# Reordering of the sync and GpSimd programs across batches, with the split of `g` moved later on ScalarE and VectorE

A Trainium2 kernel in raw Bass, reviewed for correctness before it was run.

## The reference

~~~python
import numpy as np
import jax
import jax.numpy as jnp
def _softmax(x, axis=-1):
    return jax.nn.softmax(x, axis=axis)
def _gelu(x):
    return jax.nn.gelu(x, approximate=True)
def _silu(x):
    return jax.nn.silu(x)
def _sigmoid(x):
    return jax.nn.sigmoid(x)
def _layernorm(x, axis=-1, eps=1e-05):
    m = jnp.mean(x, axis=axis, keepdims=True)
    v = jnp.var(x, axis=axis, keepdims=True)
    return (x - m) / jnp.sqrt(v + eps)
def _scatter_add(tgt, idx, src, axis=0):
    return tgt.at[idx].add(src)
def _segment_sum(src, seg, n):
    return jax.ops.segment_sum(src, seg, n)
kernel_name = 'mk_adj_resnorm_d2_adj_r2_a6e598'
def setup_inputs(seed: int=0):
    np.random.seed(seed)
    _w = jnp.asarray
    def _rec_inputs():
        import jax
        import jax.numpy as jnp
        _gk = jax.random.key(seed)
        x = -0.0003929 + 0.9999 * jax.random.normal(jax.random.fold_in(_gk, 1), (8, 1024, 128), jnp.float32)
        _w = (1.0 + jnp.arange(1024, dtype=jnp.float32)) ** (-0.5)
        _w = _w / _w.mean()
        _pij = jnp.clip(0.015625 * _w[:, None] * _w[None, :], 0.0, 1.0)
        _a = jax.random.uniform(jax.random.fold_in(_gk, 2), (8, 1024, 1024)) < _pij
        _af = _a.astype(jnp.float32)
        adj = _af
        return (x, adj)
    x, adj = _rec_inputs()
    def _L0_gnn_setup():
        import jax, jax.numpy as jnp
        import numpy as np
        NEG = 9000000000000000.0
        key = jax.random.key(seed)
        ks = jax.random.split(key, 7)
        B, N, DIN, H, DOUT = (128, 256, 128, 128, 128)
        x = jax.random.normal(ks[0], (B, N, DIN), dtype=jnp.float32)
        mask = (jax.random.uniform(ks[1], (B, N, N)) > 0.5).astype(jnp.float32)
        def lin(k, fan_in, fan_out):
            kw, kb = jax.random.split(k)
            bound = 1.0 / np.sqrt(fan_in)
            W = jax.random.uniform(kw, (fan_in, fan_out), minval=-bound, maxval=bound, dtype=jnp.float32)
            b = jax.random.uniform(kb, (fan_out,), minval=-bound, maxval=bound, dtype=jnp.float32)
            return (W, b)
        Wv, bv = lin(ks[2], DIN, H)
        Wk, bk = lin(ks[3], DIN, H)
        Wq, bq = lin(ks[4], DIN, H)
        Wo, bo = lin(ks[5], H, DOUT)
        return {'x': x, 'mask': mask, 'Wv': Wv, 'bv': bv, 'Wk': Wk, 'bk': bk, 'Wq': Wq, 'bq': bq, 'Wo': Wo, 'bo': bo}
    _L0_gnn_all = _L0_gnn_setup()
    _L0_gnn_in = {k: v for k, v in _L0_gnn_all.items() if k in ('Wv', 'bv', 'Wk', 'bk', 'Wq', 'bq', 'Wo', 'bo')}
    del _L0_gnn_all
    def _L1_gnn_setup():
        import jax, jax.numpy as jnp
        import numpy as np
        B, N, D = (2, 2048, 128)
        key = jax.random.key(seed)
        ks = jax.random.split(key, 6)
        return {'hidden': jax.random.normal(ks[0], (B, N, D), dtype=jnp.float32), 'mask': jax.random.uniform(ks[1], (B, N, N), dtype=jnp.float32), 'W_w': jax.random.normal(ks[2], (D, D), dtype=jnp.float32) * 0.05, 'W_b': jax.random.normal(ks[3], (D,), dtype=jnp.float32) * 0.05, 'a_w': jax.random.normal(ks[4], (2 * D,), dtype=jnp.float32) * 0.05, 'a_b': jax.random.normal(ks[5], (1,), dtype=jnp.float32) * 0.05}
    _L1_gnn_all = _L1_gnn_setup()
    _L1_gnn_in = {k: v for k, v in _L1_gnn_all.items() if k in ('W_w', 'W_b', 'a_w', 'a_b')}
    del _L1_gnn_all
    return {'x': x, 'adj': adj, 'L0_gnn_Wv': _L0_gnn_in['Wv'], 'L0_gnn_bv': _L0_gnn_in['bv'], 'L0_gnn_Wk': _L0_gnn_in['Wk'], 'L0_gnn_bk': _L0_gnn_in['bk'], 'L0_gnn_Wq': _L0_gnn_in['Wq'], 'L0_gnn_bq': _L0_gnn_in['bq'], 'L0_gnn_Wo': _L0_gnn_in['Wo'], 'L0_gnn_bo': _L0_gnn_in['bo'], 'L1_gnn_W_w': _L1_gnn_in['W_w'], 'L1_gnn_W_b': _L1_gnn_in['W_b'], 'L1_gnn_a_w': _L1_gnn_in['a_w'], 'L1_gnn_a_b': _L1_gnn_in['a_b']}
def reference(x, adj, L0_gnn_Wv, L0_gnn_bv, L0_gnn_Wk, L0_gnn_bk, L0_gnn_Wq, L0_gnn_bq, L0_gnn_Wo, L0_gnn_bo, L1_gnn_W_w, L1_gnn_W_b, L1_gnn_a_w, L1_gnn_a_b):
    import jax
    import jax.numpy as jnp
    def _L0_gnn_ref(x, mask, Wv, bv, Wk, bk, Wq, bq, Wo, bo):
        import jax, jax.numpy as jnp
        import numpy as np
        NEG = 9000000000000000.0
        v = jax.nn.relu(jnp.einsum('bnd,dh->bnh', x, Wv) + bv)
        q = jax.nn.relu(jnp.einsum('bnd,dh->bnh', x, Wq) + bq)
        k = jax.nn.relu(jnp.einsum('bnd,dh->bnh', x, Wk) + bk)
        scores = jnp.einsum('bnh,bmh->bnm', q, k)
        att = jax.nn.softmax(scores * mask - NEG * (1.0 - mask), axis=2)
        out = jnp.einsum('bnm,bmh->bnh', att, v)
        out = jax.nn.relu(jnp.einsum('bnh,ho->bno', out, Wo) + bo)
        return out
    def _L1_gnn_ref(hidden, mask, W_w, W_b, a_w, a_b):
        import jax, jax.numpy as jnp
        import numpy as np
        B, N, D = (2, 2048, 128)
        h = jnp.einsum('bnd,ed->bne', hidden, W_w) + W_b
        Dh = h.shape[-1]
        a1, a2 = (a_w[:Dh], a_w[Dh:])
        e = h @ a1
        f = h @ a2
        logits = e[:, :, None] + f[:, None, :] + a_b[0]
        u = mask * jnp.exp(logits)
        a = u / jnp.sum(u, axis=2, keepdims=True)
        h_prime = jnp.einsum('bnm,bmd->bnd', a, h)
        return h_prime
    x = _layernorm(x + _L0_gnn_ref(x, adj, L0_gnn_Wv, L0_gnn_bv, L0_gnn_Wk, L0_gnn_bk, L0_gnn_Wq, L0_gnn_bq, L0_gnn_Wo, L0_gnn_bo), axis=-1)
    x = _layernorm(x + _L1_gnn_ref(x, adj, L1_gnn_W_w, L1_gnn_W_b, L1_gnn_a_w, L1_gnn_a_b), axis=-1)
    return x
_drawn_inputs = setup_inputs
def setup_inputs(seed=0):
    import zlib
    import numpy as np
    out = dict(_drawn_inputs(seed))
    spreads = {}
    factors = {'L0_gnn_bv': 4.866, 'L0_gnn_bk': 8.0, 'L0_gnn_bq': 8.0}
    for name, (base, spread) in spreads.items():
        noise = np.random.default_rng([zlib.crc32(name.encode()), seed]).standard_normal(out[name].shape)
        drawn = base * np.exp(spread * noise) if base else spread * noise
        out[name] = jnp.asarray(drawn.astype(out[name].dtype))
    for name, factor in factors.items():
        out[name] = (out[name] * factor).astype(out[name].dtype)
    return out
~~~

## The kernel before

This version passed the check below.

~~~python
from contextlib import ExitStack
import concourse.bass as bass
from concourse import mybir
F32 = mybir.dt.float32
F32R = mybir.dt.float32r
BF16 = mybir.dt.bfloat16
ACT = mybir.ActivationFunctionType
ALU = mybir.AluOpType
AX_X = mybir.AxisListType.X
EPS = 1e-5
PENALTY = float(2 ** 53)
def resnorm_kernel(nc, x, adj, Wv, bv, Wk, bk, Wq, bq, Wo, bo, Ww, Wb, aw, ab, out):
    B, N, D = x.shape
    P = 128
    T = N // P
    HALF = N // 2
    TH = T // 2
    PAIR = 2 * P
    E1 = D + 2
    G1 = D + 1
    RING = 2
    LOADS = 12
    assert D == P and T == 8 and B % 2 == 0 and B >= 4
    with ExitStack() as ctx:
        def sb(name, shape, dt=F32):
            return ctx.enter_context(nc.sbuf_tensor(name, shape, dt))
        def psum(name):
            return ctx.enter_context(nc.psum_tensor(name, [P, 512], F32))
        def sem(name):
            return ctx.enter_context(nc.semaphore(name))
        adj_in = sb("adj_in", [P, RING, N])
        penalty = [sb(f"penalty{p}", [P, T, N], BF16) for p in range(2)]
        adj_t = sb("adj_t", [P, T, N], F32R)
        prob = [sb(f"prob{p}", [P, N]) for p in range(2)]
        prob_th = [sb(f"prob_th{p}", [P, T, PAIR], F32R) for p in range(2)]
        prob_tl = [sb(f"prob_tl{p}", [P, T, PAIR], F32R) for p in range(2)]
        qh, ql, kh, kl = (sb(n, [P, N], F32R) for n in ("qh", "ql", "kh", "kl"))
        qf = sb("qf", [P, N])
        kvf = sb("kvf", [P, N])
        xth, xtl = sb("xth", [P, N], F32R), sb("xtl", [P, N], F32R)
        vh, vl = sb("vh", [P, T, D], F32R), sb("vl", [P, T, D], F32R)
        avh, avl = sb("avh", [P, N], F32R), sb("avl", [P, N], F32R)
        x_in = [sb(f"x_in{p}", [P, T, D]) for p in range(2)]
        x1 = sb("x1", [P, T, D])
        h = sb("h", [P, T, E1])
        g = sb("g", [P, T, 2, G1], F32R)
        gs = sb("gs", [P, T, G1])
        out_sb = sb("out_sb", [P, T, D])
        ident = sb("ident", [P, P])
        ident16 = sb("ident16", [P, P], BF16)
        wqh, wql, wkh, wkl, wvh, wvl, woh, wol = (
            sb(n, [P, D], F32R) for n in ("wqh", "wql", "wkh", "wkl", "wvh", "wvl", "woh", "wol"))
        w1h, w1l = sb("w1h", [P, E1], F32R), sb("w1l", [P, E1], F32R)
        bv_row, bo_row, h_bias = sb("bv_row", [P, D]), sb("bo_row", [P, D]), sb("h_bias", [P, E1])
        cols = sb("cols", [P, 8])
        BQ, BK, A1, A2, WB, AB = range(6)
        neg_max = sb("neg_max", [P, T])
        row_sum = [sb(f"row_sum{p}", [P, T]) for p in range(2)]
        inv_sum = sb("inv_sum", [P, T])
        ef = sb("ef", [P, T, 2])
        den, inv_den, scale1 = (sb(n, [P, T]) for n in ("den", "inv_den", "scale1"))
        stat0, stat1 = sb("stat0", [P, T, 6]), sb("stat1", [P, T, 6])
        mv0, mv1 = sb("mv0", [P, T, 2]), sb("mv1", [P, T, 2])
        var0, var1, rstd0, rstd1 = (sb(n, [P, T]) for n in ("var0", "var1", "rstd0", "rstd1"))
        minus_half = sb("minus_half", [P, T])
        raw = [x1[:, j, :] for j in range(5)]
        w1f = gs[:, 0:2, :].rearrange("p a b -> p (a b)")[:, 0:E1]
        wb_wide = out_sb[:, 0, :]
        rhs1 = gs[:, 2:4, :].rearrange("p a b -> p (a b)")[:, 0:E1]
        s_ps = ctx.enter_context(nc.psum_tensor("s_ps", [P, 2, HALF], F32))
        pt_ps = [psum(f"pt_ps{k}") for k in range(2)]
        av_ps = psum("av_ps")
        m_ps = [psum(f"m_ps{k}") for k in range(2)]
        at_ps = psum("at_ps")
        at16 = at_ps[:, :].bitcast(BF16).rearrange("p (c n) -> p c n", n=P)
        w_in = sem("w_in")
        ident_ok, raw_ok, w_ok, set_full, set_ok = (sem(n) for n in ("ident_ok", "raw_ok", "w_ok", "set_full", "set_ok"))
        adj_arrived = [sem(f"adj_arrived{r}") for r in range(RING)]
        x_arrived = [sem(f"x_arrived{p}") for p in range(2)]
        out_free = sem("out_free")
        penalty_done = sem("penalty_done")
        adjt_full, adjt_done = sem("adjt_full"), sem("adjt_done")
        xt_full, xth_done, xtl_done = sem("xt_full"), sem("xth_done"), sem("xtl_done")
        q_full, q_evac, k_full, k_evac = (sem(n) for n in ("q_full", "q_evac", "k_full", "k_evac"))
        qh_done, ql_done, kh_done, kl_done = (sem(n) for n in ("qh_done", "ql_done", "kh_done", "kl_done"))
        v_full, v_evac, vh_done, vl_done = (sem(n) for n in ("v_full", "v_evac", "vh_done", "vl_done"))
        s_full, z_done, p_done = sem("s_full"), sem("z_done"), sem("p_done")
        pt_full, pth_done, ptl_done = sem("pt_full"), sem("pth_done"), sem("ptl_done")
        av_full, avh_done, avl_done = sem("av_full"), sem("avh_done"), sem("avl_done")
        inv_done = sem("inv_done")
        o_full, o_evac, y_done = (sem(n) for n in ("o_full", "o_evac", "y_done"))
        stat0_done, mv0_done, var0_done, rstd0_done, x1_done = (
            sem(n) for n in ("stat0_done", "mv0_done", "var0_done", "rstd0_done", "x1_done"))
        x1t_full, x1th_done, x1tl_done = sem("x1t_full"), sem("x1th_done"), sem("x1tl_done")
        h_full, h_evac = sem("h_full"), sem("h_evac")
        ef_done, g_done, gh_done, gl_done = (sem(n) for n in ("ef_done", "g_done", "gh_done", "gl_done"))
        agg_full, agg_done = sem("agg_full"), sem("agg_done")
        den_done, inv_den_done, scale1_done = (sem(n) for n in ("den_done", "inv_den_done", "scale1_done"))
        f_mul, f_add = sem("f_mul"), sem("f_add")
        stat1_done, mv1_done, var1_done, rstd1_done, centred, out_done = (
            sem(n) for n in ("stat1_done", "mv1_done", "var1_done", "rstd1_done", "centred", "out_done"))
        passed = sem("passed")
        x_dram = x.rearrange("b (t p) d -> b p t d", p=P)
        out_dram = out.rearrange("b (t p) d -> b p t d", p=P)
        adj_dram = adj.rearrange("b (t p) m -> b t p m", p=P)
        def batch(dram, b):
            return dram[bass.ds(b, 1)].squeeze(0)
        def is_first(b, i=0):
            return isinstance(b, int) and b == 0 and i == 0
        def half(ap, k):
            return ap[:, k * HALF:(k + 1) * HALF]
        def blk(ap, i):
            return ap[:, i * P:(i + 1) * P]
        def over(ap, n):
            return ap.unsqueeze(2).broadcast_to([P, ap.shape[1], n])
        def rows(ap, n):
            return ap.unsqueeze(1).broadcast_to([P, n, ap.shape[1]])
        def in_order(eng, head, rest, tail):
            head()
            rest(0, 0, False, True)
            with eng.Fori(0, (B - 2) // 2) as k:
                rest(2 * k + 1, 1, True, True)
                rest(2 * k + 2, 0, True, True)
            rest(B - 1, (B - 1) % 2, True, False)
            tail()
        def stand_alone(eng):
            eng.sem_inc(passed, 1)
        block = ctx.enter_context(nc.Block())
        @block.sync
        def _(sp):
            def load_x(b, p, prev):
                if prev:
                    sp.wait_ge(y_done, 2 * (b - 1))
                sp.dma_start(x_in[p][:, :, :], batch(x_dram, b)).then_inc(x_arrived[p], 16)
            def load_adj(b, i, first=False):
                if not first:
                    sp.wait_ge(penalty_done, T * b + i - RING + 1)
                sp.dma_start(adj_in[:, i % RING, :], batch(adj_dram, b)[i]).then_inc(adj_arrived[i % RING], 16)
            def store(b):
                sp.wait_ge(out_done, b + 1)
                sp.dma_start(batch(out_dram, b), out_sb[:, :, :]).then_inc(out_free, 16)
            def head():
                load_x(0, 0, False)
                weights = ((raw[0], Wq), (raw[1], Wk), (raw[2], Wv), (raw[3], Wo), (raw[4], Ww))
                for dst, src in weights:
                    sp.dma_start(dst, src).then_inc(w_in, 16)
                with nc.allow_non_contiguous_dma(reason="a few vectors, once"):
                    for c, vec in ((BQ, bq), (BK, bk), (WB, Wb)):
                        sp.dma_start(cols[:, c:c + 1], vec.unsqueeze(1)).then_inc(w_in, 16)
                    sp.dma_start(cols[:, A1:A2 + 1], aw.rearrange("(c p) -> p c", c=2)).then_inc(w_in, 16)
                sp.dma_start(cols[:, AB:AB + 1], ab.partition_broadcast(P)).then_inc(w_in, 16)
                sp.dma_start(bv_row[:, :], bv.partition_broadcast(P)).then_inc(w_in, 16)
                sp.dma_start(bo_row[:, :], bo.partition_broadcast(P)).then_inc(w_in, 16)
                for i in range(T):
                    load_adj(0, i, i < RING)
            def rest(b, p, prev, nxt):
                if nxt:
                    load_x(b + 1, 1 - p, prev)
                    for i in range(T):
                        load_adj(b + 1, i)
                if prev:
                    store(b - 1)
            def tail():
                store(B - 1)
                sp.wait_ge(out_free, 16 * (B + 1))
            in_order(sp, head, rest, tail)
        @block.gpsimd
        def _(pool):
            gp = nc.gpsimd
            def convert(b, i, p, used):
                if used:
                    pool.wait_ge(adjt_done, T * (b - 2) + i + 1)
                pool.wait_ge(adj_arrived[i % RING], 16 * ((T // RING) * b + i // RING + 1))
                stand_alone(pool)
                gp.tensor_scalar(penalty[p][:, i, :], adj_in[:, i % RING, :], -PENALTY, PENALTY,
                                 ALU.mult, ALU.add).then_inc(penalty_done, 1)
            def rstd(b, mv, var, rstd, mv_done, var_done, rstd_done):
                pool.wait_ge(mv_done, T * (b + 1))
                stand_alone(pool)
                gp.tensor_scalar(var[:, :], mv[:, :, 1], EPS, None, ALU.add).then_inc(var_done, 1)
                pool.wait_ge(var_done, b + 1)
                gp.tensor_tensor(rstd[:, :], var[:, :], minus_half[:, :], ALU.pow).then_inc(rstd_done, 1)
            def weigh(b):
                pool.wait_ge(ef_done, b + 1)
                gp.tensor_tensor(h[:, :, 0:D], h[:, :, 0:D], over(ef[:, :, 1], D), ALU.mult).then_inc(g_done, 1)
                gp.tensor_copy(h[:, :, D:G1], ef[:, :, 1:2]).then_inc(g_done, 1)
            def residual1(b):
                pool.wait_ge(scale1_done, b + 1)
                gp.tensor_tensor(gs[:, :, 0:D], gs[:, :, 0:D], over(scale1[:, :], D), ALU.mult).then_inc(f_mul, 1)
                pool.wait_ge(f_mul, b + 1)
                gp.tensor_tensor(gs[:, :, 0:D], gs[:, :, 0:D], x1[:, :, :], ALU.add).then_inc(f_add, 1)
            def norm1(b):
                rstd(b, mv1, var1, rstd1, mv1_done, var1_done, rstd1_done)
                pool.wait_ge(out_free, 16 * (b + 1))
                gp.tensor_tensor(out_sb[:, :, :], gs[:, :, 0:D], over(mv1[:, :, 0], D), ALU.subtract).then_inc(centred, 1)
                pool.wait_ge(centred, b + 1)
                pool.wait_ge(rstd1_done, b + 1)
                gp.tensor_tensor(out_sb[:, :, :], out_sb[:, :, :], over(rstd1[:, :], D), ALU.mult).then_inc(out_done, 1)
            def head():
                gp.memset(ident[:, :], 1.0).then_inc(ident_ok, 1)
                pool.wait_ge(ident_ok, 1)
                gp.affine_select(out=ident[:, :], in_=ident[:, :], compare_op=ALU.is_equal, fill=0.0, base=0,
                                 pattern=[[-1, P]], channel_multiplier=1).then_inc(ident_ok, 1)
                gp.memset(minus_half[:, :], -0.5).then_inc(out_free, 16)
                pool.wait_ge(ident_ok, 2)
                gp.tensor_copy(ident16[:, :], ident[:, :]).then_inc(ident_ok, 1)
                for i in range(T):
                    convert(0, i, 0, False)
            def rest(b, p, prev, nxt):
                if nxt:
                    for i in range(4):
                        convert(b + 1, i, 1 - p, prev)
                if prev:
                    weigh(b - 1)
                if nxt:
                    convert(b + 1, 4, 1 - p, prev)
                    convert(b + 1, 5, 1 - p, prev)
                if prev:
                    residual1(b - 1)
                if nxt:
                    convert(b + 1, 6, 1 - p, prev)
                    convert(b + 1, 7, 1 - p, prev)
                rstd(b, mv0, var0, rstd0, mv0_done, var0_done, rstd0_done)
                if prev:
                    norm1(b - 1)
            def tail():
                weigh(B - 1)
                residual1(B - 1)
                norm1(B - 1)
            in_order(pool, head, rest, tail)
        @block.scalar
        def _(act):
            sc = nc.scalar
            def probs(b, i, p):
                act.wait_ge(z_done, T * b + i + 1)
                sc.activation(prob[i % 2][:, :], prob[i % 2][:, :], ACT.Exp, bias=neg_max[:, i:i + 1], scale=-1.0,
                              accum_out=row_sum[p][:, i:i + 1]).then_inc(p_done, 1)
            def prob_hi(b, i):
                n = i // 2
                if not (isinstance(b, int) and 4 * b + n - 1 <= 0):
                    act.wait_ge(av_full, (T // 2) * b + n - 1)
                for k in range(2):
                    act.wait_ge(pt_full, 2 * (T * b + i) + k + 1)
                    sc.activation(prob_th[n % 2][:, k * TH:(k + 1) * TH, (i % 2) * P:(i % 2 + 1) * P],
                                  pt_ps[k][:, :].rearrange("p (c n) -> p c n", n=P), ACT.Copy).then_inc(pth_done, 1)
            def adj_back(b, i):
                act.wait_ge(adjt_full, T * b + i + 1)
                sc.activation(adj_t[:, :, i * P:(i + 1) * P], at16, ACT.Copy, bias=1.0,
                              scale=-1.0 / PENALTY).then_inc(adjt_done, 1)
            def av_hi(b, n):
                act.wait_ge(av_full, (T // 2) * b + n + 1)
                sc.activation(avh[:, n * PAIR:(n + 1) * PAIR], av_ps[:, 0:PAIR], ACT.Copy).then_inc(avh_done, 1)
            def both_hi(b, full, done):
                for k in range(2):
                    act.wait_ge(full, 2 * b + k + 1)
                    sc.activation(half(xth, k), m_ps[k][:, :], ACT.Copy).then_inc(done, 1)
            def q_out(b):
                for k in range(2):
                    act.wait_ge(q_full, 2 * b + k + 1)
                    sc.activation(half(qf, k), m_ps[k][:, :], ACT.Relu, bias=cols[:, BQ:BQ + 1]).then_inc(q_evac, 1)
                for k in range(2):
                    act.wait_ge(q_evac, 2 * b + k + 1)
                    sc.activation(half(qh, k), half(qf, k), ACT.Copy, scale=-1.0).then_inc(qh_done, 1)
            def k_out(b, prev):
                if prev:
                    act.wait_ge(vl_done, 2 * b)
                for k in range(2):
                    act.wait_ge(k_full, 2 * b + k + 1)
                    sc.activation(half(kvf, k), m_ps[k][:, :], ACT.Relu, bias=cols[:, BK:BK + 1]).then_inc(k_evac, 1)
                for k in range(2):
                    act.wait_ge(k_evac, 2 * b + k + 1)
                    sc.activation(half(kh, k), half(kvf, k), ACT.Copy).then_inc(kh_done, 1)
            def v_hi(b):
                for k in range(2):
                    act.wait_ge(v_evac, 2 * b + k + 1)
                    sc.activation(vh[:, k * TH:(k + 1) * TH, :], half(kvf, k).rearrange("p (t d) -> p t d", d=D),
                                  ACT.Relu).then_inc(vh_done, 1)
            def exp_ef(b):
                act.wait_ge(h_evac, (T // 2) * (b + 1))
                sc.activation(ef[:, :, :], h[:, :, D:E1], ACT.Exp).then_inc(ef_done, 1)
            def g_hi(b):
                act.wait_ge(g_done, 2 * (b + 1))
                sc.activation(g[:, :, 0, :], h[:, :, 0:G1], ACT.Copy).then_inc(gh_done, 1)
            def start(b, p, prev, cur):
                if cur:
                    probs(b, 0, p)
                if prev:
                    av_hi(b - 1, 3)
                    adj_back(b - 1, 0)
                if cur:
                    prob_hi(b, 0)
                    probs(b, 1, p)
                    v_hi(b)
                if prev:
                    adj_back(b - 1, 1)
                if cur:
                    prob_hi(b, 1)
                    probs(b, 2, p)
                if prev:
                    adj_back(b - 1, 2)
                if cur:
                    prob_hi(b, 2)
                    probs(b, 3, p)
                    av_hi(b, 0)
                if prev:
                    adj_back(b - 1, 3)
                if cur:
                    prob_hi(b, 3)
                    probs(b, 4, p)
                if prev:
                    adj_back(b - 1, 4)
            def rest(b, p, prev, nxt):
                prob_hi(b, 4)
                probs(b, 5, p)
                if prev:
                    both_hi(b - 1, x1t_full, x1th_done)
                av_hi(b, 1)
                if prev:
                    adj_back(b - 1, 5)
                prob_hi(b, 5)
                probs(b, 6, p)
                if prev:
                    exp_ef(b - 1)
                if nxt:
                    both_hi(b + 1, xt_full, xth_done)
                if prev:
                    adj_back(b - 1, 6)
                    g_hi(b - 1)
                probs(b, 7, p)
                if nxt:
                    q_out(b + 1)
                if prev:
                    adj_back(b - 1, 7)
                if nxt:
                    k_out(b + 1, True)
                av_hi(b, 2)
                prob_hi(b, 6)
                prob_hi(b, 7)
                start(b + 1, 1 - p, True, nxt)
            def head():
                both_hi(0, xt_full, xth_done)
                act.wait_ge(w_in, 16 * LOADS)
                q_out(0)
                k_out(0, False)
                start(0, 0, False, True)
            def tail():
                both_hi(B - 1, x1t_full, x1th_done)
                exp_ef(B - 1)
                g_hi(B - 1)
                for i in range(5, T):
                    adj_back(B - 1, i)
            in_order(act, head, rest, tail)
        @block.vector
        def _(dve):
            v = nc.vector
            def mask_max(b, i, p):
                dve.wait_ge(s_full, T * b + i + 1)
                dve.wait_ge(penalty_done, T * b + i + 1)
                if not (isinstance(b, int) and T * b + i < 2):
                    dve.wait_ge(pt_full, 2 * (T * b + i - 1))
                stand_alone(dve)
                v.tensor_tensor_reduce(out=prob[i % 2][:, :], in0=s_ps[:, :, :].rearrange("p a n -> p (a n)"),
                                       in1=penalty[p][:, i, :], scale=1.0, scalar=3e38, op0=ALU.add, op1=ALU.min,
                                       accum_out=neg_max[:, i:i + 1]).then_inc(z_done, 1)
            def prob_lo(b, i):
                n = i // 2
                for k in range(2):
                    at = (slice(None), slice(k * TH, (k + 1) * TH), slice((i % 2) * P, (i % 2 + 1) * P))
                    dve.wait_ge(pth_done, 2 * (T * b + i) + k + 1)
                    v.tensor_tensor(prob_tl[n % 2][at], pt_ps[k][:, :].rearrange("p (c n) -> p c n", n=P),
                                    prob_th[n % 2][at].bitcast(F32), ALU.subtract).then_inc(ptl_done, 1)
            def av_lo(b, n):
                dve.wait_ge(avh_done, (T // 2) * b + n + 1)
                at = slice(n * PAIR, (n + 1) * PAIR)
                v.tensor_tensor(avl[:, at], av_ps[:, 0:PAIR], avh[:, at].bitcast(F32), ALU.subtract).then_inc(avl_done, 1)
            def both_lo(b, hi_done, done):
                for k in range(2):
                    dve.wait_ge(hi_done, 2 * b + k + 1)
                    v.tensor_tensor(half(xtl, k), m_ps[k][:, :], half(xth, k).bitcast(F32), ALU.subtract).then_inc(done, 1)
            def qk_lo(b):
                for k in range(2):
                    dve.wait_ge(qh_done, 2 * b + k + 1)
                    v.scalar_tensor_tensor(out=half(ql, k), in0=half(qf, k), scalar=-1.0, in1=half(qh, k).bitcast(F32),
                                           op0=ALU.mult, op1=ALU.subtract).then_inc(ql_done, 1)
                for k in range(2):
                    dve.wait_ge(kh_done, 2 * b + k + 1)
                    v.tensor_tensor(half(kl, k), half(kvf, k), half(kh, k).bitcast(F32), ALU.subtract).then_inc(kl_done, 1)
            def v_out(b):
                dve.wait_ge(kl_done, 2 * (b + 1))
                for k in range(2):
                    dve.wait_ge(v_full, 2 * b + k + 1)
                    v.tensor_tensor(half(kvf, k).rearrange("p (t d) -> p t d", d=D),
                                    m_ps[k][:, :].rearrange("p (t d) -> p t d", d=D),
                                    rows(bv_row[:, :], TH), ALU.add).then_inc(v_evac, 1)
            def v_lo(b):
                for k in range(2):
                    dve.wait_ge(vh_done, 2 * b + k + 1)
                    v.scalar_tensor_tensor(out=vl[:, k * TH:(k + 1) * TH, :].rearrange("p t d -> p (t d)"), in0=half(kvf, k), scalar=0.0,
                                           in1=vh[:, k * TH:(k + 1) * TH, :].rearrange("p t d -> p (t d)").bitcast(F32), op0=ALU.max,
                                           op1=ALU.subtract).then_inc(vl_done, 1)
            def o_out(b, p):
                dve.wait_ge(p_done, T * (b + 1))
                v.reciprocal(inv_sum[:, :], row_sum[p][:, :]).then_inc(inv_done, 1)
                dve.wait_ge(inv_done, b + 1)
                if not (isinstance(b, int) and b == 0):
                    dve.wait_ge(f_add, b)
                for j in range(T):
                    k = j // TH
                    if j % TH == 0:
                        dve.wait_ge(o_full, 2 * b + k + 1)
                    v.scalar_tensor_tensor(out=x1[:, j, :], in0=blk(m_ps[k], j % TH), scalar=inv_sum[:, j:j + 1],
                                           in1=bo_row[:, :], op0=ALU.mult, op1=ALU.add).then_inc(o_evac, 1)
            def stats(b, src, stat, mv, stat_done, mv_done):
                for j in range(T):
                    v.bn_stats(stat[:, j, :], src[:, j, 0:D]).then_inc(stat_done, 1)
                for j in range(T):
                    if j == 0:
                        dve.wait_ge(stat_done, T * (b + 1))
                        stand_alone(dve)
                    v.bn_aggr(mv[:, j, :], stat[:, j, :]).then_inc(mv_done, 1)
            def residual0(b, p):
                for k in range(2):
                    y = x1[:, k * TH:(k + 1) * TH, :].rearrange("p t d -> p (t d)")
                    dve.wait_ge(o_evac, T * b + (k + 1) * TH)
                    v.scalar_tensor_tensor(out=y, in0=y, scalar=0.0,
                                           in1=x_in[p][:, k * TH:(k + 1) * TH, :].rearrange("p t d -> p (t d)"),
                                           op0=ALU.max, op1=ALU.add).then_inc(y_done, 1)
                dve.wait_ge(y_done, 2 * (b + 1))
                stats(b, x1, stat0, mv0, stat0_done, mv0_done)
            def norm0(b):
                dve.wait_ge(rstd0_done, b + 1)
                for j in range(T):
                    v.tensor_scalar(x1[:, j, :], x1[:, j, :], mv0[:, j, 0:1], rstd0[:, j:j + 1],
                                    ALU.subtract, ALU.mult).then_inc(x1_done, 1)
            def h_out(b):
                for u in range(T // 2):
                    dve.wait_ge(h_full, (T // 2) * b + u + 1)
                    v.tensor_tensor(h[:, 2 * u:2 * u + 2, :],
                                    m_ps[u % 2][:, 0:2 * E1].rearrange("p (t e) -> p t e", e=E1),
                                    rows(h_bias[:, :], 2), ALU.add).then_inc(h_evac, 1)
            def g_lo(b):
                dve.wait_ge(gh_done, b + 1)
                v.tensor_tensor(g[:, :, 1, :], h[:, :, 0:G1], g[:, :, 0, :].bitcast(F32), ALU.subtract).then_inc(gl_done, 1)
            def agg_out(b, i):
                dve.wait_ge(agg_full, T * b + i + 1)
                v.tensor_reduce(gs[:, i, :], m_ps[i % 2][:, 0:2 * G1].rearrange("p (a e) -> p e a", a=2),
                                AX_X, ALU.add).then_inc(agg_done, 1)
            def scale_out(b):
                dve.wait_ge(agg_done, T * (b + 1))
                v.tensor_tensor(den[:, :], gs[:, :, D], ef[:, :, 0], ALU.mult).then_inc(den_done, 1)
                dve.wait_ge(den_done, b + 1)
                v.reciprocal(inv_den[:, :], den[:, :]).then_inc(inv_den_done, 1)
                dve.wait_ge(inv_den_done, b + 1)
                v.tensor_tensor(scale1[:, :], inv_den[:, :], ef[:, :, 0], ALU.mult).then_inc(scale1_done, 1)
            def stats1(b):
                dve.wait_ge(f_add, b + 1)
                stats(b, gs, stat1, mv1, stat1_done, mv1_done)
            def start(b, p, prev, cur, prev2):
                if cur:
                    mask_max(b, 0, p)
                if prev:
                    av_lo(b - 1, 3)
                if prev2:
                    scale_out(b - 2)
                if cur:
                    mask_max(b, 1, p)
                    prob_lo(b, 0)
                    v_out(b)
                    mask_max(b, 2, p)
                    v_lo(b)
                    prob_lo(b, 1)
                if prev:
                    o_out(b - 1, 1 - p)
                if cur:
                    mask_max(b, 3, p)
                    prob_lo(b, 2)
                    av_lo(b, 0)
                if prev:
                    residual0(b - 1, 1 - p)
                if cur:
                    mask_max(b, 4, p)
                    prob_lo(b, 3)
                if prev2:
                    stats1(b - 2)
                if prev:
                    norm0(b - 1)
            def rest(b, p, prev, nxt):
                mask_max(b, 5, p)
                prob_lo(b, 4)
                if prev:
                    both_lo(b - 1, x1th_done, x1tl_done)
                av_lo(b, 1)
                mask_max(b, 6, p)
                prob_lo(b, 5)
                if prev:
                    h_out(b - 1)
                if nxt:
                    both_lo(b + 1, xth_done, xtl_done)
                mask_max(b, 7, p)
                if prev:
                    g_lo(b - 1)
                if nxt:
                    qk_lo(b + 1)
                av_lo(b, 2)
                prob_lo(b, 6)
                prob_lo(b, 7)
                if prev:
                    for i in range(T):
                        agg_out(b - 1, i)
                start(b + 1, 1 - p, True, nxt, prev)
            def head():
                dve.wait_ge(w_in, 16 * LOADS)
                v.tensor_copy(wb_wide, cols[:, WB:WB + 1].broadcast_to([P, P])).then_inc(raw_ok, 1)
                dve.wait_ge(raw_ok, 1)
                dve.wait_ge(ident_ok, 2)
                for k, hi in enumerate((wqh, wkh, wvh, woh)):
                    v.tensor_copy(hi[:, :], raw[k]).then_inc(w_ok, 1)
                v.tensor_copy(rhs1[:, 0:D], ident[:, :]).then_inc(w_ok, 1)
                v.tensor_copy(rhs1[:, D:E1], cols[:, A1:A2 + 1]).then_inc(w_ok, 1)
                dve.wait_ge(w_ok, 6)
                for k, (hi, lo) in enumerate(((wqh, wql), (wkh, wkl), (wvh, wvl), (woh, wol))):
                    v.tensor_tensor(lo[:, :], raw[k], hi[:, :].bitcast(F32), ALU.subtract).then_inc(set_ok, 1)
                both_lo(0, xth_done, xtl_done)
                dve.wait_ge(set_full, 2)
                v.tensor_copy(w1f, m_ps[0][:, 0:E1]).then_inc(set_ok, 1)
                v.tensor_copy(h_bias[:, :], m_ps[1][:, 0:E1]).then_inc(set_ok, 1)
                dve.wait_ge(set_ok, 6)
                v.tensor_copy(w1h[:, :], w1f).then_inc(set_ok, 1)
                v.tensor_scalar(h_bias[:, D:D + 1], h_bias[:, D:D + 1], cols[:, AB:AB + 1], None,
                                ALU.add).then_inc(set_ok, 1)
                dve.wait_ge(set_ok, 8)
                v.tensor_tensor(w1l[:, :], w1f, w1h[:, :].bitcast(F32), ALU.subtract).then_inc(set_ok, 1)
                qk_lo(0)
                start(0, 0, False, True, False)
            def tail():
                both_lo(B - 1, x1th_done, x1tl_done)
                h_out(B - 1)
                g_lo(B - 1)
                for i in range(T):
                    agg_out(B - 1, i)
                scale_out(B - 1)
                stats1(B - 1)
            in_order(dve, head, rest, tail)
        @block.tensor
        def _(pe):
            def product(dst, lhs, rhs, done=None):
                (lh, ll), (rh, rl) = lhs, rhs
                pe.matmul(dst, lh, rh, start=True, stop=False)
                pe.matmul(dst, lh, rl, start=False, stop=False)
                return pe.matmul(dst, ll, rh, start=False, stop=True)
            def scores(b, i):
                if i == 0:
                    pe.wait_ge(ql_done, 2 * (b + 1))
                    pe.wait_ge(kl_done, 2 * (b + 1))
                if not (isinstance(b, int) and T * b + i == 0):
                    pe.wait_ge(z_done, T * b + i)
                for k in range(2):
                    last = product(s_ps[:, k, :], (blk(qh, i), blk(ql, i)), (half(kh, k), half(kl, k)))
                last.then_inc(s_full, 1)
            def transpose_p(b, i):
                pe.wait_ge(p_done, T * b + i + 1)
                for k in range(2):
                    if not (isinstance(b, int) and T * b + i == 0):
                        pe.wait_ge(ptl_done, 2 * (T * b + i) + k - 1)
                    for c in range(TH):
                        last = pe.transpose(blk(pt_ps[k], c), blk(prob[i % 2], k * TH + c), ident[:, :])
                    last.then_inc(pt_full, 1)
            def attend(b, n):
                if n == 0:
                    pe.wait_ge(vl_done, 2 * (b + 1))
                pe.wait_ge(ptl_done, 2 * (T * b + 2 * n + 2))
                if not (isinstance(b, int) and 4 * b + n == 0):
                    pe.wait_ge(avl_done, (T // 2) * b + n)
                for c in range(T):
                    first, end = c == 0, c == T - 1
                    pe.matmul(av_ps[:, 0:PAIR], vh[:, c, :], prob_th[n % 2][:, c, :], start=first, stop=False)
                    pe.matmul(av_ps[:, 0:PAIR], vh[:, c, :], prob_tl[n % 2][:, c, :], start=False, stop=False)
                    last = pe.matmul(av_ps[:, 0:PAIR], vl[:, c, :], prob_th[n % 2][:, c, :], start=False, stop=end)
                last.then_inc(av_full, 1)
            def transpose_adj(b, i, p):
                pe.wait_ge(penalty_done, T * b + i + 1)
                if not (isinstance(b, int) and T * b + i == 0):
                    pe.wait_ge(adjt_done, T * b + i)
                for c in range(T):
                    last = pe.transpose(at16[:, c, :], blk(penalty[p][:, i, :], c), ident16[:, :])
                last.then_inc(adjt_full, 1)
            def project_v(b):
                pe.wait_ge(xtl_done, 2 * (b + 1))
                for k in range(2):
                    if isinstance(b, int) and b < 2:
                        pe.wait_ge(k_evac, 2 * b + k + 1)
                    else:
                        pe.wait_ge(agg_done, T * (b - 2) + 6 + k + 1)
                    for c in range(TH):
                        t = k * TH + c
                        last = product(blk(m_ps[k], c), (blk(xth, t), blk(xtl, t)), (wvh[:, :], wvl[:, :]))
                    last.then_inc(v_full, 1)
            def project_out(b, nxt):
                pe.wait_ge(avl_done, (T // 2) * (b + 1))
                for k in range(2):
                    if nxt:
                        pe.wait_ge(v_evac, 2 * (b + 1) + k + 1)
                    else:
                        pe.wait_ge(agg_done, T * (b - 1) + 6 + k + 1)
                    for c in range(TH):
                        t = k * TH + c
                        last = product(blk(m_ps[k], c), (blk(avh, t), blk(avl, t)), (woh[:, :], wol[:, :]))
                    last.then_inc(o_full, 1)
            def transpose_x1(b):
                pe.wait_ge(x1_done, T * (b + 1))
                for k in range(2):
                    pe.wait_ge(o_evac, T * b + (k + 1) * TH)
                    for c in range(TH):
                        last = pe.transpose(blk(m_ps[k], c), x1[:, k * TH + c, :], ident[:, :])
                    last.then_inc(x1t_full, 1)
            def project_h(b):
                pe.wait_ge(x1tl_done, 2 * (b + 1))
                for u in range(T // 2):
                    if u >= 2:
                        pe.wait_ge(h_evac, (T // 2) * b + u - 1)
                    for c in range(2):
                        t = 2 * u + c
                        last = product(m_ps[u % 2][:, c * E1:(c + 1) * E1], (blk(xth, t), blk(xtl, t)),
                                       (w1h[:, :], w1l[:, :]))
                    last.then_inc(h_full, 1)
            def transpose_x(b, p, prev):
                if isinstance(b, int):
                    pe.wait_ge(x_arrived[p], 16 * (b // 2 + 1))
                else:
                    pe.wait_ge(x_arrived[p], 8 * (b - p) + 16)
                for k in range(2):
                    if prev:
                        pe.wait_ge(h_evac, (T // 2) * (b - 2) + 2 + k + 1)
                    elif b == 1:
                        pe.wait_ge(v_evac, k + 1)
                    for c in range(TH):
                        last = pe.transpose(blk(m_ps[k], c), x_in[p][:, k * TH + c, :], ident[:, :])
                    last.then_inc(xt_full, 1)
            def aggregate(b, i, free, n):
                if i == 0:
                    pe.wait_ge(gl_done, b + 1)
                pe.wait_ge(adjt_done, T * b + i + 1)
                pe.wait_ge(free, n)
                for c in range(T):
                    last = pe.matmul(m_ps[i % 2][:, 0:2 * G1], adj_t[:, c, i * P:(i + 1) * P],
                                     g[:, c, :, :].rearrange("p a e -> p (a e)"), start=(c == 0), stop=(c == T - 1))
                last.then_inc(agg_full, 1)
            def project_q(b):
                pe.wait_ge(xtl_done, 2 * (b + 1))
                for k in range(2):
                    product(m_ps[k][:, :], (wqh[:, :], wql[:, :]), (half(xth, k), half(xtl, k))).then_inc(q_full, 1)
            def project_k(b):
                for k in range(2):
                    pe.wait_ge(q_evac, 2 * b + k + 1)
                    product(m_ps[k][:, :], (wkh[:, :], wkl[:, :]), (half(xth, k), half(xtl, k))).then_inc(k_full, 1)
            def start(b, p, prev, cur):
                if cur:
                    scores(b, 0)
                if prev:
                    attend(b - 1, 3)
                    transpose_adj(b - 1, 0, 1 - p)
                if cur:
                    scores(b, 1)
                    transpose_p(b, 0)
                    project_v(b)
                if prev:
                    transpose_adj(b - 1, 1, 1 - p)
                if cur:
                    scores(b, 2)
                if prev:
                    project_out(b - 1, cur)
                if cur:
                    transpose_p(b, 1)
                if prev:
                    transpose_adj(b - 1, 2, 1 - p)
                if cur:
                    scores(b, 3)
                    transpose_p(b, 2)
                    attend(b, 0)
                if prev:
                    transpose_adj(b - 1, 3, 1 - p)
                if cur:
                    scores(b, 4)
                    transpose_p(b, 3)
                if prev:
                    transpose_adj(b - 1, 4, 1 - p)
            def rest(b, p, prev, nxt):
                scores(b, 5)
                transpose_p(b, 4)
                attend(b, 1)
                if prev:
                    transpose_x1(b - 1)
                    transpose_adj(b - 1, 5, 1 - p)
                scores(b, 6)
                transpose_p(b, 5)
                if prev:
                    project_h(b - 1)
                if nxt:
                    transpose_x(b + 1, 1 - p, prev)
                if prev:
                    transpose_adj(b - 1, 6, 1 - p)
                scores(b, 7)
                if nxt:
                    project_q(b + 1)
                if prev:
                    transpose_adj(b - 1, 7, 1 - p)
                if nxt:
                    project_k(b + 1)
                attend(b, 2)
                transpose_p(b, 6)
                transpose_p(b, 7)
                if prev:
                    for i in range(T):
                        if i >= 2:
                            aggregate(b - 1, i, agg_done, T * (b - 1) + i - 1)
                        elif nxt:
                            aggregate(b - 1, i, k_evac, 2 * (b + 1) + i + 1)
                        else:
                            aggregate(b - 1, i, h_evac, (T // 2) * (b - 1) + 2 + i + 1)
                start(b + 1, 1 - p, True, nxt)
            def head():
                pe.wait_ge(ident_ok, 3)
                transpose_x(0, 0, False)
                pe.wait_ge(w_ok, 6)
                pe.wait_ge(xtl_done, 2)
                pe.matmul(m_ps[0][:, 0:E1], raw[4], rhs1, start=True, stop=True).then_inc(set_full, 1)
                pe.matmul(m_ps[1][:, 0:E1], wb_wide, rhs1, start=True, stop=True).then_inc(set_full, 1)
                pe.wait_ge(set_ok, 9)
                project_q(0)
                project_k(0)
                start(0, 0, False, True)
            def tail():
                transpose_x1(B - 1)
                project_h(B - 1)
                for i in range(5, T):
                    transpose_adj(B - 1, i, 1)
                for i in range(T):
                    if i < 2:
                        aggregate(B - 1, i, h_evac, (T // 2) * (B - 1) + 2 + i + 1)
                    else:
                        aggregate(B - 1, i, agg_done, T * (B - 1) + i - 1)
            in_order(pe, head, rest, tail)
_INS = ["x", "adj", "L0_gnn_Wv", "L0_gnn_bv", "L0_gnn_Wk", "L0_gnn_bk", "L0_gnn_Wq", "L0_gnn_bq", "L0_gnn_Wo",
        "L0_gnn_bo", "L1_gnn_W_w", "L1_gnn_W_b", "L1_gnn_a_w", "L1_gnn_a_b"]
def kernel(**inputs):
    import numpy as _np
    import concourse.bacc as _bacc
    from concourse.bass_utils import run_bass_kernel_spmd as _run
    nc = _bacc.Bacc("TRN2", target_bir_lowering=False, num_devices=1)
    arrays, args = {}, []
    for name in _INS:
        a = _np.ascontiguousarray(inputs[name])
        arrays[f"in_{name}_dram"] = a
        args.append(nc.dram_tensor(f"in_{name}_dram", a.shape, mybir.dt.from_np(a.dtype), kind="ExternalInput").ap())
    args.append(nc.dram_tensor("out_dram", inputs["x"].shape, F32, kind="ExternalOutput").ap())
    resnorm_kernel(nc, *args)
    r = _run(nc, [arrays], core_ids=[0])
    return r.results[0]["out_dram"]
~~~

## The change

The change re-paces the GpSimd program so that the second layer's residual and norm of batch b-2 and the first norm's `rstd` of batch b-1 are interleaved with the mask conversions for batch b+1. GpSimd's long elementwise work then no longer bunches at the end of a pass. The sync queue's output store moves to b-2 to match, placed between the adjacency loads. `g_hi` and `g_lo` move later so that ScalarE and VectorE do not stall on `weigh`.

~~~diff
--- before.py
+++ after.py
@@ -152,19 +152,29 @@
                 sp.dma_start(bv_row[:, :], bv.partition_broadcast(P)).then_inc(w_in, 16)
                 sp.dma_start(bo_row[:, :], bo.partition_broadcast(P)).then_inc(w_in, 16)
                 for i in range(T):
                     load_adj(0, i, i < RING)
-            def rest(b, p, prev, nxt):
-                if nxt:
-                    load_x(b + 1, 1 - p, prev)
-                    for i in range(T):
+            def batch_pass(b, p, prev2, nxt):
+                if nxt:
+                    load_x(b + 1, 1 - p, not (isinstance(b, int) and b == 0))
+                    for i in range(T - 3):
                         load_adj(b + 1, i)
-                if prev:
-                    store(b - 1)
-            def tail():
-                store(B - 1)
-                sp.wait_ge(out_free, 16 * (B + 1))
-            in_order(sp, head, rest, tail)
+                if prev2:
+                    store(b - 2)
+                if nxt:
+                    for i in range(T - 3, T):
+                        load_adj(b + 1, i)
+            head()
+            batch_pass(0, 0, False, True)
+            batch_pass(1, 1, False, True)
+            with sp.Fori(1, (B - 2) // 2) as k:
+                batch_pass(2 * k, 0, True, True)
+                batch_pass(2 * k + 1, 1, True, True)
+            batch_pass(B - 2, 0, True, True)
+            batch_pass(B - 1, 1, True, False)
+            store(B - 2)
+            store(B - 1)
+            sp.wait_ge(out_free, 16 * (B + 1))
         @block.gpsimd
         def _(pool):
             gp = nc.gpsimd
             def convert(b, i, p, used):
@@ -205,30 +215,43 @@
                 pool.wait_ge(ident_ok, 2)
                 gp.tensor_copy(ident16[:, :], ident[:, :]).then_inc(ident_ok, 1)
                 for i in range(T):
                     convert(0, i, 0, False)
-            def rest(b, p, prev, nxt):
-                if nxt:
-                    for i in range(4):
+            def batch_pass(b, p, prev, prev2, nxt):
+                if nxt:
+                    convert(b + 1, 0, 1 - p, prev)
+                if prev2:
+                    residual1(b - 2)
+                if nxt:
+                    for i in (1, 2, 3):
                         convert(b + 1, i, 1 - p, prev)
                 if prev:
+                    rstd(b - 1, mv0, var0, rstd0, mv0_done, var0_done, rstd0_done)
+                if nxt:
+                    convert(b + 1, 4, 1 - p, prev)
+                if prev2:
+                    norm1(b - 2)
+                if nxt:
+                    convert(b + 1, 5, 1 - p, prev)
+                if prev:
                     weigh(b - 1)
-                if nxt:
-                    convert(b + 1, 4, 1 - p, prev)
-                    convert(b + 1, 5, 1 - p, prev)
-                if prev:
-                    residual1(b - 1)
                 if nxt:
                     convert(b + 1, 6, 1 - p, prev)
                     convert(b + 1, 7, 1 - p, prev)
-                rstd(b, mv0, var0, rstd0, mv0_done, var0_done, rstd0_done)
-                if prev:
-                    norm1(b - 1)
-            def tail():
-                weigh(B - 1)
-                residual1(B - 1)
-                norm1(B - 1)
-            in_order(pool, head, rest, tail)
+            head()
+            batch_pass(0, 0, False, False, True)
+            batch_pass(1, 1, True, False, True)
+            with pool.Fori(1, (B - 2) // 2) as k:
+                batch_pass(2 * k, 0, True, True, True)
+                batch_pass(2 * k + 1, 1, True, True, True)
+            batch_pass(B - 2, 0, True, True, True)
+            batch_pass(B - 1, 1, True, True, False)
+            residual1(B - 2)
+            rstd(B - 1, mv0, var0, rstd0, mv0_done, var0_done, rstd0_done)
+            norm1(B - 2)
+            weigh(B - 1)
+            residual1(B - 1)
+            norm1(B - 1)
         @block.scalar
         def _(act):
             sc = nc.scalar
             def probs(b, i, p):
@@ -324,9 +347,8 @@
                 if nxt:
                     both_hi(b + 1, xt_full, xth_done)
                 if prev:
                     adj_back(b - 1, 6)
-                    g_hi(b - 1)
                 probs(b, 7, p)
                 if nxt:
                     q_out(b + 1)
                 if prev:
@@ -334,8 +356,10 @@
                 if nxt:
                     k_out(b + 1, True)
                 av_hi(b, 2)
                 prob_hi(b, 6)
+                if prev:
+                    g_hi(b - 1)
                 prob_hi(b, 7)
                 start(b + 1, 1 - p, True, nxt)
             def head():
                 both_hi(0, xt_full, xth_done)
@@ -496,14 +520,14 @@
                     h_out(b - 1)
                 if nxt:
                     both_lo(b + 1, xth_done, xtl_done)
                 mask_max(b, 7, p)
-                if prev:
-                    g_lo(b - 1)
                 if nxt:
                     qk_lo(b + 1)
                 av_lo(b, 2)
                 prob_lo(b, 6)
+                if prev:
+                    g_lo(b - 1)
                 prob_lo(b, 7)
                 if prev:
                     for i in range(T):
                         agg_out(b - 1, i)
~~~

## The check

The check is the build for the chip, then a run in the instruction-level simulator with its race detector on. The run must end, and the outputs must be finite and agree with the reference within bounds. The ways it can end:

A. it passes
B. a data race: two accesses to the same memory (SBUF, PSUM or DRAM) that nothing orders, a PSUM bank conflict among them
C. a semaphore race: a wait that different increments can meet, or an increment or clear that is not ordered with a wait and can change what the wait sees
D. deadlock or hang: instructions wait on each other for ever, whether the build finds the cycle, the simulator stops, or the run times out
E. NaN or inf turns up in an output or on the way
F. wrong values: finite, but they differ from the reference by more than the check allows
G. a read of memory that was never written or still holds another tile's data, or an access out of bounds
H. the build refuses the kernel: no space, an operand or instruction that the hardware rules do not allow, or a check of the builder such as low-precision accumulation
I. the chip stops the program with an error

## The review, before the run

Notation: phase c is the phase whose scores belong to batch c. B = 8 and T = 8.

**Trip counts.** The new loops run passes 0 and 1, then `Fori(1, 3)` for 2 to 5, then 6 and 7. The GpSimd tail adds residual1/norm1 of 6 and 7, rstd0 of 7 and weigh of 7. Each of rstd0, weigh, residual1, norm1 and store runs once per batch, in order, so all totals match.

**Least trusted place: `residual1` now runs one pass later.** Before, residual1(b-1) ran in pass b. Now residual1(b-2) runs in pass b, behind `convert(b + 1, 0, 1 - p, prev)`. Its `f_add` guards `x1`: o_out(b') does `dve.wait_ge(f_add, b')`, so o_out(b-1) needs residual1(b-2). The sync queue still opens pass b with load_x(b+1), which waits `y_done >= 2*b`, meaning residual0(b-1). That comes after o_out(b-1) on VectorE.

With b = 2, the first pass with `prev2`:
- SP: load_x(3) waits `y_done >= 4`. Only residual0 increments `y_done`, twice per batch. residual0(0) has brought it to 2, so SP needs residual0(1).
- VectorE: in start(2), o_out(1) precedes residual0(1) and waits `f_add >= 1`. Only residual1(0) supplies that increment.
- GpSimd: residual1(0) sits in pass 2 after convert(3,0). That convert waits `adj_arrived[0] >= 16*(4*3+0+1) = 208`.
- Batches 0 to 2 put 12 even tiles into the ring, which gives 192. The 13th is load_adj(3,0).
- SP issues load_adj(3,0) after load_x(3), where it is blocked.

The cycle is closed: load_x(3), residual0(1), o_out(1), residual1(0), convert(3,0), load_adj(3,0), load_x(3). Nothing prefetches across the batch border, since pass 1 loads only tiles (2,0) to (2,7). A ring of two does not help, because SP executes its waits in program order. In the earlier version, residual1(0) belonged to GpSimd pass 1, whose adjacency loads sat behind `y_done >= 2`. o_out(0) has no `f_add` wait, so there was no cycle.

**Passes 0 and 1.** In pass 0 SP skips the wait. In pass 1 load_x(2) needs only residual0(0), which is reachable. rstd0(0) follows convert(2,3), which needs adj_back(0,3). That comes before norm0(0) is required, so norm0(0) proceeds. The program reaches phase 2.

**Other orderings checked.**
- `gs`: agg_out(c-1) overwrites it after norm1(c-2) has read it. The chain is weigh after `pool.wait_ge(centred, b + 1)`, then `g_done`, g_hi, g_lo, aggregate. Safe.
- `out_sb`: norm1(c-2) waits `out_free >= 16*(c-1)`, which is the memset plus stores through c-3. Safe.
- store(b-2) before tiles 5 to 7: norm1(b-2) precedes convert(b+1,5) and needs only loads 0 to 4. No second cycle here.
- `x1`: the `f_add` wait does prevent an overwrite. The fault is in progress, not in data.
- `ef`, `h`: scale_out(c-2) reads `ef` before h_out(c-1) lets exp_ef(c-1) overwrite it. weigh(c-1) still precedes g_hi and g_lo.
- `adj_in` and `penalty`: the `penalty_done` and `adjt_done` waits are unchanged and their counts still match.
- Moved g_hi and g_lo: both sit between split 6 and split 7 on their engines. transpose_p(c,7) needs probs(c,7) and prob_lo(c,6), which stand before them, and aggregate still follows `gl_done`. No cycle.
- PSUM bank users, operand shapes, dtypes and arithmetic are untouched. No new uninitialised read or numeric risk appears.

A working order would issue some adjacency loads before load_x(b+1), or run residual1(b-2) ahead of convert(b+1,0).

Chances: A 2%, B 2%, C 1%, D 93%, E 0%, F 1%, G 0%, H 1%, I 0%.

Forecast: D.

## The result

The version deadlocked.

~~~text
DeadlockException: Deadlock detected!
simulate(): machine quiescent with 19 timeline(s) still parked — deadlock:
  core 0 I-1093: parked on DeviceAcquire { device: Engine { engine: Activation, component: WAIT_STAGE }, role: OTHER, parts: DeviceParts { mask: 65535, mode: 0 } }
  core 0 I-1093: parked on SemWait { wait: SyncWait { sync_type: semaphore, id: 130, ant_name: Some("z_done"), wait_mode: sem_ge_reg, wait_value: None, wait_reg: Some("Activation_tmp_1090") }, receive_overhead_ns: 8 }
  core 0 I-1095: parked on DeviceAcquire { device: Engine { engine: Activation, component: WAIT_STAGE }, role: OTHER, parts: DeviceParts { mask: 65535, mode: 0 } }
  core 0 I-3636: parked on DeviceAcquire { device: Engine { engine: PE, component: WAIT_STAGE }, role: OTHER, parts: DeviceParts { mask: 65535, mode: 0 } }
  core 0 I-3636: parked on SemWait { wait: SyncWait { sync_type: semaphore, id: 130, ant_name: Some("z_done"), wait_mode: sem_ge_reg, wait_value: None, wait_reg: Some("PE_tmp_3633") }, receive_overhead_ns: 29 }
  core 0 I-3637: parked on DeviceAcquire { device: Engine { engine: PE, component: WAIT_STAGE }, role: OTHER, parts: DeviceParts { mask: 65535, mode: 0 } }
  core 0 I-3638: parked on DeviceAcquire { device: Engine { engine: PE, component: WAIT_STAGE }, role: OTHER, parts: DeviceParts { mask: 65535, mode: 0 } }
  core 0 I-3639: parked on DeviceAcquire { device: Engine { engine: PE, component: WAIT_STAGE }, role: OTHER, parts: DeviceParts { mask: 65535, mode: 0 } }
  core 0 I-3640: parked on DeviceAcquire { device: Engine { engine: PE, component: WAIT_STAGE }, role: OTHER, parts: DeviceParts { mask: 65535, mode: 0 } }
  core 0 I-3641: parked on DeviceAcquire { device: Engine { engine: PE, component: WAIT_STAGE }, role: OTHER, parts: DeviceParts { mask: 65535, mode: 0 } }
  core 0 I-433: parked on SemWait { wait: SyncWait { sync_type: semaphore, id: 106, ant_name: Some("adj_arrived0"), wait_mode: sem_ge_reg, wait_value: None, wait_reg: Some("Pool_tmp_430") }, receive_overhead_ns: 8 }
  core 0 I-4804: parked on SemWait { wait: SyncWait { sync_type: semaphore, id: 141, ant_name: Some("y_done"), wait_mode: sem_ge_reg, wait_value: None, wait_reg: Some("SP_tmp_121") }, receive_overhead_ns: 0 }
  core 0 I-4872: parked on SemWait { wait: SyncWait { sync_type: semaphore, id: 162, ant_name: Some("f_add"), wait_mode: sem_ge_reg, wait_value: None, wait_reg: Some("DVE_tmp_1632") }, receive_overhead_ns: 11 }
  core 0 I-4892: parked on DeviceAcquire { device: Engine { engine: PE, component: WAIT_STAGE }, role: OTHER, parts: DeviceParts { mask: 65535, mode: 0 } }
[cut]
~~~

## The repair

A later version passed the same check. Against the failing version:

~~~diff
--- before.py
+++ after.py
@@ -155,9 +155,9 @@
                     load_adj(0, i, i < RING)
             def batch_pass(b, p, prev2, nxt):
                 if nxt:
-                    load_x(b + 1, 1 - p, not (isinstance(b, int) and b == 0))
                     for i in range(T - 3):
                         load_adj(b + 1, i)
+                    load_x(b + 1, 1 - p, not (isinstance(b, int) and b == 0))
                 if prev2:
                     store(b - 2)
                 if nxt:
~~~

## Why

The change put two pieces of work in orders that contradict each other. On the sync queue, `batch_pass` still opens with `load_x(b + 1, 1 - p, ...)`, and every adjacency load of batch b+1 follows it. On GpSimd, `residual1(b - 2)` moved into pass b, behind `convert(b + 1, 0, 1 - p, prev)`. Each engine executes its waits in program order.

The cycle first closes at pass 2, the first trip of the new loops. Take each engine in its code order.

- **Sync:** `load_x(3)` precedes `load_adj(3, 0)`. With b = 3, `sp.wait_ge(y_done, 2 * (b - 1))` asks for 4. Each `residual0` adds two, so `residual0(1)` must finish first.
- **VectorE:** in `start(2)`, `o_out(1)` precedes `residual0(1)`. It waits `dve.wait_ge(f_add, b)` with b = 1. This is the first `f_add` wait in the VectorE program, because `o_out(0)` skips it and `stats1(0)` comes later.
- **GpSimd:** the only increment that can meet it is in `residual1(0)`, which stands after `convert(3, 0)`. That convert waits for `adj_arrived[0]` to reach 16·(4·3 + 0 + 1) = 208. Batches 0 to 2 supply 12 even tiles, or 192.
- The missing 16 come from `load_adj(3, 0)`, which stands behind the blocked `load_x(3)`.

The lines that the tool shows include these three waits: `y_done` with an SP register, `f_add` with a DVE register and `adj_arrived0` with a Pool register. The two parked `z_done` waits follow from them. VectorE has finished `mask_max(2, 2)` when it stops, so `z_done` stands at 19. In ScalarE's order `probs(2, 3)` needs 20, and in TensorE's order `scores(2, 4)` needs 20. The `DeviceAcquire` lines shown are on Activation and PE, the two engines held at `z_done`.

The earlier version had the same `load_x` position and passed. There `residual1(0)` ran in GpSimd pass 1, behind loads of batch 2. The `load_x(2)` ahead of those loads asked for `y_done` at 2, which comes from `residual0(0)`, and `o_out(0)` has no `f_add` wait.

The repair moves one line: `load_x` now comes after the first five `load_adj` calls.

- `load_adj(3, 0)` then waits only for `penalty_done` at 8·3 + 0 − 2 + 1 = 23, which pass 1 reaches.
- `convert(3, 0)` runs. `residual1(0)` follows, because `scale_out(0)` stands before `o_out(1)` on VectorE.
- `f_add` reaches 1, `o_out(1)` and `residual0(1)` run, and `y_done` reaches 4.
- Loads 2 to 4 ask for `penalty_done` at 25, 26 and 27, that is converts (3,0), (3,1) and (3,2). Of these, (3,1) and (3,2) follow `residual1(0)`. None of the three needs `load_x(3)`, so the sync queue reaches it.

This is a cure, not a silencing. The `y_done` guard on `x_in` and the `f_add` guard on `x1` are both unchanged; only the position of the `load_x` line, with its guard, has moved.

The passing version keeps the move of `g_hi` and `g_lo`, the store moved to b-2 and split into the loads, and the reordered GpSimd pass. None of them is a fault by itself. The moved `residual1` is half of the cycle, and it passed the check once the first five loads ran ahead of `load_x`. Running `residual1(b - 2)` ahead of `convert(b + 1, 0, ...)` should also break this cycle; not run.

The tool prints register names, not values, so the trip comes from counting the code. The list is cut before all 19 parked timelines are shown.

## On a chip

By the code the same semaphore waits would be unsatisfiable on a chip, so the kernel would hang until the execution timeout; not run there. The Trainium skill, "Debugging Trainium Hangs", names an unsatisfiable set of semaphore waits as a cause of kernel hangs.

## The review in hindsight

The review was right, and it named the three waits of the cycle, all of which the tool printed. The deciding step was to follow the move of `residual1` through its consumer: "so o_out(b-1) needs residual1(b-2)". It then asked what stood ahead of the producer and ahead of the load that the producer needed.

The count settled it: `adj_arrived[0]` had to reach 208, and 12 even tiles give 192. "Nothing prefetches across the batch border" closed the obvious escape. The comparison with the earlier version explained why the same `load_x` position had been harmless.

Its first suggested order, "issue some adjacency loads before load_x(b+1)", is the repair that passed. Its second, `residual1` ahead of the convert, was not run.

## What to carry to other kernels

When work moves to a later pass on one engine, list who waits for its increments, then what now stands in front of it on its own engine. Follow that predecessor back to its producer, including the program order of a load queue: a load held at a guard holds every load written behind it. Check the first pass in which all the conditional pieces are active, because the passes before it can run cleanly. A cycle of this kind can be cured by reordering independent loads while the guards stay unchanged.
